# A change to a kernel

A Trainium2 kernel in raw Bass. Each change is traced through the code before it is run; then its result is given, and at the end why.

## The inputs

The reference program's inputs, by name, type and shape:

~~~text
x: float32 [32, 64, 128]
ctx_1024: float32 [32, 1601, 128]
L0_xattn_Wq: float32 [128, 128]
L0_xattn_bq: float32 [128]
L0_xattn_Wk: float32 [128, 128]
L0_xattn_bk: float32 [128]
L0_xattn_Wv: float32 [128, 128]
L0_xattn_bv: float32 [128]
L0_xattn_Wo: float32 [128, 128]
L0_attn_w_qkv: float32 [128, 384]
L0_attn_b_qkv: float32 [384]
L0_attn_a_q: float32 [8, 16]
L0_attn_b_q: float32 [16, 8]
L0_attn_a_v: float32 [8, 16]
L0_attn_b_v: float32 [16, 8]
L0_attn_w_proj: float32 [128, 128]
L0_attn_b_proj: float32 [128]
L0_ffn_gate_w: float32 [8, 128]
L0_ffn_w1: float32 [8, 512, 128]
L0_ffn_w2: float32 [8, 128, 512]
L0_ffn_w3: float32 [8, 512, 128]
~~~

## The kernel

This version passes the check below. Parts that the changes do not touch are left out, as marked.

~~~python
from contextlib import ExitStack
import concourse.bass as bass
from concourse import mybir
import numpy as np
F32 = mybir.dt.float32
BF16 = mybir.dt.bfloat16
U32 = mybir.dt.uint32
ALU = mybir.AluOpType
ACT = mybir.ActivationFunctionType
AX = mybir.AxisListType
B, N, C = 32, 64, 128
M = 1601
H, D = 16, 8
T = B * N
TILES = T // 128
PAIRS = H // 2
GROUPS = 2
GP = PAIRS // GROUPS
MT = -(-M // 128)
MPAD = MT * 128
LAST_ROWS = M - 128 * (MT - 1)
K_PART = [0, 0, 0, 1, 1, 2]
Q_PART = [0, 1, 2, 0, 1, 0]
SLOTS = len(K_PART)
ROWS = SLOTS * 2 * D
CUTS = [(0, 402), (402, 400), (802, 400), (1202, 399)]
NCUT = len(CUTS)
UC = GP * NCUT
S1_AT = [1, 1, 1, 2, 1, 1, 1, 2, 1, 1, 1, 2, 1]
S1_AHEAD = UC // 2
M_AT = 8
K_AT = {2: 0, 4: 1, 7: 2, 9: 3}
KMID_AT = {5: 0, 7: 1, 10: 2, 12: 3}
V_AT = {0: 0, 2: 1, 4: 2, 6: 3}
QST_AT = 3
Y_AT = 10
S2_BACK = [[2, 2, 5] + [3] * (MT - 3), [3] * MT]
VT = 4
NV = -(-MT // VT)
EXPERTS, HID, TOPK = 8, 512, 2
HT = HID // 128
CHUNK = 512
CHUNKS = T // CHUNK
CT = CHUNK // 128
EPS = 1e-5
SCALE = float(D) ** -0.5
LORA = 2.0
R = 16
LN_STEPS = 3 + TILES // 4
QUARTERS = TILES // 4
QW = T // QUARTERS
VS = 2 * D + 1
SUM_ROWS = [16 + n % 16 for n in range(32)]
N_SW = 14
FIRST, LAST = 1, B // 2 - 3
INS = {
    "x": (T, C), "ctxT": (B, C, M), "WqT": (C, C), "WkT": (C, C), "WvT": (C, C), "WoP": (128, GROUPS, 2, C), "WoT": (C, C),
    "bq": (C, 1), "bk": (C, 1), "bv": (C, 128), "wqT": (C, C), "wk": (C, C), "wvT": (C, C),
    "sbq": (C, 1), "sbk": (C, 1), "sbv": (C, 128), "aqT": (R, C), "bbq": (R, C), "avT": (R, C), "bbv": (R, C),
    "Wp": (C, C), "query_heads": (128, 2), "bp": (1, C), "gateT": (C, EXPERTS), "W1T": (C, EXPERTS, HID),
    "W3T": (C, EXPERTS, HID), "W2T": (128, EXPERTS, HT, C),
    "ident": (128, 128), "head_rows": (128, 2), "head_block": (128, 128), "iota": (128, EXPERTS),
}
class Batch:
    def __init__(self, i, off):
        self.i, self.off = i, off
    def __add__(self, k):
        return Batch(self.i, self.off + k)
    def __sub__(self, k):
        return Batch(self.i, self.off - k)
def parity(b):
    return (b if isinstance(b, int) else b.off) % 2
def value(b):
    return b if isinstance(b, int) else b.i * 2 + b.off
def count(f, b):
    if isinstance(b, int):
        return f(b)
    slope = f(b.off + 2 * FIRST + 2) - f(b.off + 2 * FIRST)
    return b.i * slope + (f(b.off + 2 * FIRST) - slope * FIRST)
def uses():
    out = [("v", 0, c) for c in range(NV)] + [("m", 0, 0)]
    for b in range(B):
        for g in range(GROUPS):
            for s in range(MT):
                if s == M_AT and (g == 0 or b + 1 < B):
                    out.append(("m", b + g, 1 - g))
                if g == 1 and s == Y_AT and b:
                    out.append(("y", b - 1, 0))
                if g == 1 and s in V_AT and b + 1 < B:
                    out.append(("v", b + 1, V_AT[s]))
    out.append(("y", B - 1, 0))
    return out
ORDER = uses()
USE = {u: n for n, u in enumerate(ORDER)}
def perceiver(nc, t, out):
    ctx = ExitStack()
    scope = ExitStack()
    def sb(name, shape, dt=F32, where=ctx):
        return where.enter_context(nc.sbuf_tensor(name, shape, dt))
    def sem(name):
        return ctx.enter_context(nc.semaphore(name))
    def wait(eng, s, v):
        if not isinstance(v, int) or v > 0:
            eng.wait_ge(s, v)
    with ctx:
# ... lines 106 to 115 left out
        BQ, BK, SBQ, SBK, SBV, SBQ2 = (biases[:, n:n + 1] for n in range(6))
        WqT, WkT, WvT = (sb(n, [128, 128]) for n in ("WqT_sb", "WkT_sb", "WvT_sb"))
# ... lines 118 to 120 left out
        Kst = sb("Kst", [128, 2, PAIRS, MPAD], BF16, scope)
        Kpart = sb("Kpart", [128, 2, 3, M], BF16, scope)
        Krest = sb("Krest", [128, 2, CUTS[0][1]], F32, scope)
        V = sb("V", [128, 2, MT, PAIRS, 32], F32, scope)
        P = sb("P", [128, MT + 1, 512], F32, scope)
        ctxT = sb("ctxT_sb", [128, 2, M], F32, scope)
        Qst = sb("Qst", [128, 2, GROUPS, GP, 128], BF16, scope)
        mxc = sb("mxc", [128, 2, GP, NCUT], F32, scope)
# ... lines 129 to 131 left out
        O = sb("O", [128, 2, 128], F32, scope)
# ... lines 133 to 144 left out
        iota = sb("iota_sb", [128, EXPERTS])
# ... lines 146 to 165 left out
        nmp2 = sb("nmp2", [128, 2, 16, 3], BF16, scope2)
        rden2 = sb("rden2", [128, PAIRS, 2], F32, scope2)
        rdm2 = sb("rdm2", [128, PAIRS, 2, 2], F32, scope2)
        On2 = sb("On2", [128, 2, C], F32, scope2)
        OT2 = sb("OT2", [128, 128], F32, scope2)
        scope2.close()
        gs = sb("gs", [128, TILES, 8])
        top = sb("top", [128, TILES, 8])
        topi = sb("topi", [128, TILES, 8], U32)
        topf = sb("topf", [128, TILES, 8])
        tw = sb("tw", [128, 4, TILES])
        comb = sb("comb", [128, TILES, EXPERTS])
        comb2 = sb("comb2", [128, TILES, EXPERTS])
        sil = sb("sil", [128, 2, CHUNK])
        hT = sb("hT", [128, 2, HT, CHUNK])
        acc = sb("acc", [128, 2, CT, C])
        out_t = sb("out_t", [128, 2, CT, C])
        ps = ctx.enter_context(nc.psum_tensor("ps", [128, 8, 512], F32))
        psS1 = ps[:, 0:2, :]
        psS2 = ps[:, 2:5, :]
        psK = ps[:, 5, :]
        psO = ps[:, 6, :]
        psM = ps[:, 7, :]
        load = sem("load")
        w_in = sem("w_in")
        sw_in = sem("sw_in")
        fw_in = sem("fw_in")
        made = sem("made")
        pads = sem("pads")
        ctx_in = [sem(f"ctx_in{n}") for n in range(2)]
        kst_in = [[sem(f"kst_in{n}{g}") for g in range(GROUPS)] for n in range(2)]
        qst_in = sem("qst_in")
        s1_done = sem("s1_done")
        s2_done = sem("s2_done")
        av_done = sem("av_done")
        k_full = sem("k_full")
        bank_full = sem("bank_full")
        exp_done = sem("exp_done")
        kf_done = sem("kf_done")
        khi_done = sem("khi_done")
        max_rows = sem("max_rows")
        max_done = sem("max_done")
        nm_chain = sem("nm_chain")
        o_read = sem("o_read")
        den_done = sem("den_done")
        norm_done = sem("norm_done")
        qst_done = sem("qst_done")
        krest_done = sem("krest_done")
        kmid_done = sem("kmid_done")
        klo_done = sem("klo_done")
        kd_in = [sem(f"kd_in{n}") for n in range(2)]
        qd_in = sem("qd_in")
        bo_pe = sem("bo_pe")
        bo_done = sem("bo_done")
        v_done = sem("v_done")
        x1_done = sem("x1_done")
        ln_stat = sem("ln_stat")
        ln_std = sem("ln_std")
# ... lines 224 to 253 left out
        g_chain = sem("g_chain")
# ... lines 255 to 262 left out
        def wait_alone(eng, s, v):
            v = v if isinstance(v, int) else eng.snap(eng.to_reg(v))
            eng.wait_ge(load, 16)
            wait(eng, s, v)
        N_LOAD, N_W = 4, 7
        kd = nc.dram_tensor("k_parts", (2, 3, 128, M), BF16, kind="Internal").ap()
        sd = nc.dram_tensor("self_parts", (2, 3, 128, T), BF16, kind="Internal").ap()
        qd = nc.dram_tensor("q_parts", (3, 128, T), BF16, kind="Internal").ap()
        block = ctx.enter_context(nc.Block())
        def over_batches(eng, body):
            for b in range(2 * FIRST):
                body(b)
            with eng.Fori(FIRST, LAST + 1) as i:
                for off in range(2):
                    body(Batch(i, off))
            for b in range(2 * LAST + 2, B):
                body(b)
        def there(b, lo, hi):
            return lo <= b < hi if isinstance(b, int) else True
        def units(b, g):
            return lambda k, add: count(lambda n: k * (2 * n + g) + add, b)
        def neighbour(b, g, k):
            n = g + k
            return b + n // 2, n % 2
        def exists(j):
            return not isinstance(j, int) or 0 <= j < TILES
        def over_pairs(eng, body):
            reads_stacks = eng in (nc.vector, nc.gpsimd)
            body(0, 0)
            with eng.Fori(0, QUARTERS - 1) as i:
                if reads_stacks:
                    eng.wait_ge(stack_in, i * (32 * SLOTS) + 64 * SLOTS)
                for k in range(1, 5):
                    body(i * 4 + k, k % 2)
            for j in range(TILES - 3, TILES):
                body(j, j % 2)
        def s1_chunks(b, g):
            return [(*neighbour(b, g, 1), n) for n in range(S1_AHEAD, UC)] + \
                   [(*neighbour(b, g, 2), n) for n in range(S1_AHEAD)]
        @block.sync
        def _(sp):
# ... lines 304 to 307 left out
            sp.dma_start(WqT[:], t["WqT"]).then_inc(w_in, 16)
            sp.dma_start(WkT[:], t["WkT"]).then_inc(w_in, 16)
            sp.dma_start(BK, t["bk"]).then_inc(w_in, 16)
            sp.dma_start(ctxT[:, 0, :], t["ctxT"][0]).then_inc(ctx_in[0], 16)
            sp.dma_start(ctxT[:, 1, :], t["ctxT"][1]).then_inc(ctx_in[1], 16)
            sp.dma_start(WvT[:], t["WvT"]).then_inc(w_in, 16)
            sp.dma_start(WoP[:], t["WoP"]).then_inc(w_in, 16)
            sp.dma_start(bvc[:], t["bv"]).then_inc(w_in, 16)
            sp.dma_start(WoT[:], t["WoT"]).then_inc(w_in, 16)
            def stack_all(s0, d0, parts, part_of, dst, done):
                for part in range(3):
                    sp.wait_ge(split, s0 + [1, 3, 4][part])
                    sp.dma_start(qd[part], parts[:, part, :]).then_inc(qd_in, 16)
                    sp.wait_ge(qd_in, 16 * (d0 + part + 1))
                    for s in range(SLOTS):
                        if part_of[s] == part:
                            sp.dma_start(dst[16 * s:16 * s + 16, :, :],
                                         qd[part].rearrange("(p r) t -> r p t", r=16)).then_inc(done, 16)
            stack_all(0, 0, qparts0, Q_PART, Qall, qst_in)
            def parts_out(b):
                for c, (at, w) in enumerate(CUTS):
                    wait_alone(sp, klo_done, count(lambda n: NCUT * n + c + 1, b))
                    sp.dma_start(kd[parity(b)].rearrange("k r m -> r k m")[:, :, at:at + w],
                                 Kpart[:, parity(b), :, at:at + w]).then_inc(kd_in[parity(b)], 16)
                wait_alone(sp, kd_in[parity(b)], count(lambda n: 16 * NCUT * (n // 2 + 1), b))
            def k_stack(b, g):
                if there(b, 2, B):
                    wait_alone(sp, s2_done, count(lambda n: MT * (2 * (n - 2) + g + 1), b))
                for s in range(SLOTS):
                    sp.dma_start(Kst[16 * s:16 * s + 16, parity(b), GP * g:GP * g + GP, 0:M],
                                 kd[parity(b), K_PART[s], 64 * g:64 * g + 64].rearrange("(p r) m -> r p m", r=16))\
                      .then_inc(kst_in[parity(b)][g], 16)
            def context(b):
                wait_alone(sp, bank_full, count(lambda n: 1 + USE["v", n, NV - 1], b - 2))
                sp.dma_start(ctxT[:, parity(b), :],
                             t["ctxT"][bass.ds(value(b), 1)].rearrange("o c m -> (o c) m"))\
                  .then_inc(ctx_in[parity(b)], 16)
            parts_out(0)
            for g in range(GROUPS):
# ... lines 347 to 351 left out
            def batch(b):
                if there(b, 0, B - 2):
                    parts_out(b + 2)
                    k_stack(b + 2, 0)
                if there(b, 0, B - 3):
                    context(b + 3)
                if there(b, 0, B - 2):
                    k_stack(b + 2, 1)
            over_batches(sp, batch)
            sp.wait_ge(x1_done, B)
            for n, name in enumerate(("wqT", "wk", "wvT")):
                sp.dma_start(lw[:, n, :], t[name]).then_inc(sw_in, 16)
# ... lines 364 to 396 left out
        def _(pool):
            for n in range(2):
                nc.gpsimd.memset(Kst[96:99, n, :, :], 1.0).then_inc(pads, 1)
                pool.wait_ge(pads, 2 * n + 1)
                nc.gpsimd.memset(Kst[0:96, n, :, M:MPAD], 0.0).then_inc(pads, 1)
                pool.wait_ge(pads, 2 * n + 2)
            pool.wait_ge(ln_tr, TILES // 4)
# ... lines 404 to 406 left out
            def k_parts(b, c):
                at, w = CUTS[c]
                done = count(lambda n: NCUT * n + c + 1, b)
                pool.wait_ge(kf_done, done)
                nc.gpsimd.tensor_tensor(Krest[:, c % 2, 0:w], Krest[:, c % 2, 0:w], Kpart[:, parity(b), 0, at:at + w],
                                        ALU.subtract).then_inc(krest_done, 1)
                pool.wait_ge(kmid_done, done)
                nc.gpsimd.tensor_tensor(Kpart[:, parity(b), 2, at:at + w], Krest[:, c % 2, 0:w],
                                        Kpart[:, parity(b), 1, at:at + w], ALU.subtract).then_inc(klo_done, 1)
                pool.wait_ge(klo_done, done)
            def divide(b, g):
                pool.wait_ge(den_done, units(b, g)(2, 2))
                nc.gpsimd.tensor_tensor(On[:, g, :], O[:, g, :], den[:, g, :], ALU.mult).then_inc(norm_done, 1)
                pool.wait_ge(norm_done, units(b, g)(1, 1))
            for b in range(2):
                for c in range(NCUT):
                    k_parts(b, c)
            def batch(b):
                if there(b, 1, B):
                    divide(b - 1, 0)
                if there(b, 0, B - 2):
                    for c in range(NCUT):
                        k_parts(b + 2, c)
                if there(b, 1, B):
                    divide(b - 1, 1)
            over_batches(pool, batch)
            for g in range(GROUPS):
                divide(B - 1, g)
            pool.wait_ge(x1_done, B)
            nc.gpsimd.memset(Vall[:].rearrange("p a b c d -> p (a b c d)"), 0.0).then_inc(pads, 1)
            pool.wait_ge(pads, 7)
# ... lines 438 to 446 left out
            def key_stack(j, par):
                wait(pool, b_kst, j)
                if not isinstance(j, int) or j >= 2:
                    pool.wait_ge(b_s2, j - 1)
                nc.gpsimd.tensor_copy(K2st[0:ROWS, par, :, :], Kall[0:ROWS, :, bass.ds(j * 128, 128)])\
                  .then_inc(b_kst, 1)
            def pair(j, par):
                if exists(j + 3):
                    key_stack(j + 3, 1 - par)
# ... lines 456 to 461 left out
        def _(pe):
            mm = nc.tensor.matmul
            def turn_tiles(k, xn):
                for q in range(TILES // 4):
                    pe.wait_ge(ln_stat, LN_STEPS * k + 3 + q + 1)
                    for j in range(4):
                        last = nc.tensor.transpose(ps[:, q % 4, 128 * j:128 * j + 128], xn[:, 4 * q + j, :], ident[:])
                    last.then_inc(ln_tr, 1)
            turn_tiles(0, xn0)
            pe.wait_ge(w_in, 16 * N_W)
            for q in range(4):
                pe.wait_ge(ln_ev, q + 1)
                mm(ps[:, 4 + q, :], WqT[:], xnT0[:, 512 * q:512 * q + 512], start=True, stop=True).then_inc(proj, 1)
            def bank(kind, b, c):
                some = b if isinstance(b, int) else b.off + 2 * FIRST
                if USE[kind, some, c] == 0:
                    return
                last, bb, cc = ORDER[USE[kind, some, c] - 1]
                read, of_batch = {"v": (v_done, NV), "m": (max_rows, GROUPS), "y": (x1_done, 1)}[last]
                pe.wait_ge(read, count(lambda n: of_batch * (n + bb - some) + cc + 1, b))
            def k_chunk(b, c):
                at, w = CUTS[c]
                wait(pe, kf_done, count(lambda n: NCUT * n + c, b))
                if c == 0:
                    pe.wait_ge(ctx_in[parity(b)], count(lambda n: 16 * (n // 2 + 1), b))
                mm(psK[:, 0:w], WkT[:], ctxT[:, parity(b), at:at + w], start=True, stop=True).then_inc(k_full, 1)
            def v_chunk(b, c):
                bank("v", b, c)
                if c == 0:
                    pe.wait_ge(ctx_in[parity(b)], count(lambda n: 16 * (n // 2 + 1), b))
                for m in range(VT * c, min(VT * c + VT, MT)):
                    w = 128 if m < MT - 1 else LAST_ROWS
                    last = mm(psM[0:w, 128 * (m - VT * c):128 * (m - VT * c) + 128],
                              ctxT[:, parity(b), 128 * m:128 * m + w], WvT[:], start=True, stop=True)
                last.then_inc(bank_full, 1)
            def s1(b, g, n):
                u = units(b, g)
                j, c = divmod(n, NCUT)
                at, w = CUTS[c]
                if n == 0:
                    pe.wait_ge(qst_done, u(1, 1))
                    pe.wait_ge(kst_in[parity(b)][g], count(lambda k: 16 * SLOTS * (k // 2 + 1), b))
                wait(pe, max_done, u(UC, n - 1))
                mm(psS1[:, n % 2, 0:w], Qst[0:ROWS, parity(b), g, j, :], Kst[0:ROWS, parity(b), GP * g + j, at:at + w],
                   start=True, stop=True).then_inc(s1_done, 1)
            def max_to_rows(b, g):
                bank("m", b, g)
                pe.wait_ge(nm_chain, units(b, g)(5, 5))
                for j in range(GP):
                    last = mm(psM[96:99, 128 * j:128 * j + 128], nmp[:, g, j, :], identb[:], start=True, stop=True)
                last.then_inc(bank_full, 1)
            def s2(b, g, m):
                u = units(b, g)
                if m == 0:
                    pe.wait_ge(max_rows, u(1, 1))
                wait(pe, exp_done, u(MT, m + 1 - S2_BACK[g][m]))
                for j in range(GP):
                    last = mm(psS2[:, (m + g) % 3, 128 * j:128 * j + 128],
                              Kst[0:ROWS + 3, parity(b), GP * g + j, 128 * m:128 * m + 128],
                              Qst[0:ROWS + 3, parity(b), g, j, :], start=True, stop=True)
                last.then_inc(s2_done, 1)
            def av(b, g, m):
                u = units(b, g)
                if m == 0:
                    pe.wait_ge(v_done, count(lambda n: NV * (n + 1), b))
                    wait(pe, o_read, u(1, 0))
                pe.wait_ge(exp_done, u(MT, m + 1))
                w = 128 if m < MT - 1 else LAST_ROWS
                for j in range(GP):
                    last = mm(psO[32 * j:32 * j + 32, 0:128], V[0:w, parity(b), m, GP * g + j, :],
                              P[0:w, m, 128 * j:128 * j + 128], start=(m == 0), stop=(m == MT - 1))
                last.then_inc(av_done, 1)
            def project_out(b):
                bank("y", b, 0)
                pe.wait_ge(norm_done, units(b, 1)(1, 1))
                r = N * parity(b)
                for g in range(GROUPS):
                    for h in range(2):
                        last = mm(psM[r:r + N, 0:C], On[:, g, N * h:N * h + N], WoP[:, g, h, :],
                                  start=(g == 0 and h == 0), stop=(g == 1 and h == 1))
                last.then_inc(bank_full, 1)
            pe.wait_ge(proj_ev, 4)
            mm(ps[:, 4, 0:128], bvc[:], WoT[:], start=True, stop=True).then_inc(bo_pe, 1)
            for b in range(2):
                for c in range(NCUT):
# ... lines 547 to 576 left out
            def batch(b):
                for g in range(GROUPS):
                    step(b, g)
# ... lines 580 to 585 left out
            mm(ps[:, 4, 0:128], lora[:, 0, :], lora[:, 1, :], start=True, stop=True)
            mm(ps[:, 5, 0:128], lora[:, 2, :], lora[:, 3, :], start=True, stop=True).then_inc(lora_pe, 1)
            pe.wait_ge(lora_ev, 4)
            mm(ps[:, 6, 0:128], lw[:, 0, :], lw[:, 5, :], start=True, stop=True)
            mm(ps[:, 6, 128:256], lw[:, 2, :], lw[:, 6, :], start=True, stop=True)
            mm(ps[:, 6, 256:384], lw[:, 6, :], sbvc[:], start=True, stop=True)
            mm(ps[:, 6, 384:386], lw[:, 5, :], biases[:, 2:4], start=True, stop=True).then_inc(lora_pe, 1)
            pe.wait_ge(lora_ev, 8)
            mm(ps[:, 7, 0:128], bv2[:], Wp[:], start=True, stop=True).then_inc(lora_pe, 1)
            for q in range(QUARTERS):
                pe.wait_ge(ln_ev, 4 + max(q, 1) + 1)
                for w in range(2):
                    if q >= 2:
                        pe.wait_ge(f_done, 2 * (q - 2) + w + 1)
                    mm(ps[:, [4, 0][q % 2] + w, :], lw[:, 3 if w == 0 else 1, :], xnT1[:, QW * q:QW * q + QW],
                       start=True, stop=True).then_inc(p_full, 1)
                if q == 1:
                    pe.wait_ge(lora_ev, 9)
# ... lines 604 to 610 left out
            def scores_for_max(j, par):
                pe.wait_ge(b_st, j + 1)
                pe.wait_ge(b_kst, j + 1)
                if not isinstance(j, int) or j:
                    pe.wait_ge(b_rows, j * 2 - 1)
                for e in range(2):
                    for p in range(PAIRS):
                        last = mm(ps[:, e, N * p:N * p + N], Q2st[0:ROWS, par, e, p, :],
                                  K2st[0:ROWS, par, p, N * e:N * e + N], start=True, stop=True)
                last.then_inc(b_s1, 1)
            def rows_of_max(j, par):
                pe.wait_ge(b_chain, j * 5 + 5)
                wait(pe, b_rows, j * 2)
                for e in (1, 0):
                    for p in range(PAIRS):
                        last = mm(ps[96:99, 2 * (1 - e) + p // 4, 128 * (p % 4):128 * (p % 4) + 128],
                                  nmp2[:, par, PAIRS * e + p, :], identb[:], start=True, stop=True)
                    last.then_inc(b_nm, 1)
            def shifted_scores(j, par):
                pe.wait_ge(b_rows, j * 2 + 2)
                wait(pe, b_exp, j)
                for e in range(2):
                    for p in range(PAIRS):
                        last = mm(ps[N * e:N * e + N, 4 + p // 4, 128 * (p % 4):128 * (p % 4) + 128],
                                  K2st[0:ROWS + 3, par, p, N * e:N * e + N], Q2st[0:ROWS + 3, par, e, p, :],
                                  start=True, stop=True)
                last.then_inc(b_s2, 1)
            def values(j, par):
                pe.wait_ge(b_exp, j + 1)
                wait(pe, b_ot, j)
                for p in range(PAIRS):
                    last = mm(ps[:, 6, 2 * VS * p:2 * VS * (p + 1)], P2[:, par, p, :],
                              Vall[:, bass.ds(j, 1), p, :, :].rearrange("q o e k -> q (o e k)"), start=True, stop=True)
                last.then_inc(b_av, 1)
            def turn_outputs(j):
                pe.wait_ge(b_norm, j * 3 + 3)
                for e in range(2):
                    last = mm(ps[:, 6, 384 + N * e:384 + N * e + N], On2[:, e, :], fold[:], start=True, stop=True)
                last.then_inc(b_t, 1)
            def outputs(j):
                pe.wait_ge(b_ot, j + 1)
                wait(pe, b_x, j)
                mm(ps[:, 7, 0:C], OT2[:], Wp[:], start=True, stop=True).then_inc(b_y, 1)
            pe.wait_ge(f_done, 2 * QUARTERS)
            pe.wait_ge(vals, QUARTERS)
# ... lines 656 to 661 left out
            def pair(j, par):
                if exists(j + 2):
                    scores_for_max(j + 2, par)
                if exists(j + 1):
                    shifted_scores(j + 1, 1 - par)
                values(j, par)
                if exists(j + 2):
                    rows_of_max(j + 2, par)
                if exists(j - 1):
                    outputs(j - 1)
                turn_outputs(j)
# ... lines 673 to 679 left out
            last.then_inc(g_pe, 1)
            pe.wait_ge(g_chain, 1)
            def hidden(q, e, m):
                n = q * (EXPERTS * HT) + (HT * e + m)
                if not isinstance(n, int) or n >= 2:
                    pe.wait_ge(h_done, n - 1)
                x_q = xnT1[:, bass.ds(q * CHUNK, CHUNK)]
                mm(ps[:, m % 2, :], W1T[:, e, 128 * m:128 * m + 128], x_q, start=True, stop=True)
                mm(ps[:, 2 + m % 2, :], W3T[:, e, 128 * m:128 * m + 128], x_q, start=True, stop=True).then_inc(h_pe, 1)
            def expert_out(q, e):
                n = q * EXPERTS + e
                pe.wait_ge(h_done, n * HT + HT)
                if not isinstance(n, int) or n >= 2:
                    pe.wait_ge(y_done, n - 1)
                for k in range(CT):
                    for m in range(HT):
                        last = mm(ps[:, 5 + e % 2, 128 * k:128 * k + 128], hT[:, e % 2, m, 128 * k:128 * k + 128],
                                  W2T[:, e, m, :], start=(m == 0), stop=(m == HT - 1))
                last.then_inc(y_pe, 1)
            def chunk(q, before):
                for e in range(EXPERTS):
                    for m in range(HT):
                        hidden(q, e, m)
                        if m == 1:
                            if e:
                                expert_out(q, e - 1)
                            elif before is not None:
                                expert_out(before, EXPERTS - 1)
            chunk(0, None)
            with pe.Fori(1, CHUNKS) as q:
                chunk(q, q - 1)
            expert_out(CHUNKS - 1, EXPERTS - 1)
        @block.scalar
        def _(act):
            def deviations(k):
                act.wait_ge(ln_stat, LN_STEPS * k + 2)
                nc.scalar.activation(std[:], mv[:, :, 1], ACT.Sqrt, bias=eps[:, 0:1]).then_inc(ln_std, 1)
            def evacuate(k, xnT):
                for q in range(TILES // 4):
                    act.wait_ge(ln_tr, k * (TILES // 4) + q + 1)
                    nc.scalar.activation(xnT[:, 512 * q:512 * q + 512], ps[:, q, :], ACT.Copy).then_inc(ln_ev, 1)
            deviations(0)
            evacuate(0, xnT0)
            def k_in(b, c):
                at, w = CUTS[c]
                if c == 0 and there(b, 2, B):
                    act.wait_ge(kd_in[parity(b)], count(lambda n: 16 * NCUT * (n // 2), b))
                act.wait_ge(k_full, count(lambda n: NCUT * n + c + 1, b))
                nc.scalar.activation(Kpart[:, parity(b), 0, at:at + w], psK[:, 0:w], ACT.Identity,
                                     bias=BK).then_inc(khi_done, 1)
                wait(act, klo_done, count(lambda n: NCUT * n + c - 1, b))
                nc.scalar.activation(Krest[:, c % 2, 0:w], psK[:, 0:w], ACT.Identity, bias=BK).then_inc(kf_done, 1)
            def v_in(b, c):
                n = min(VT, MT - VT * c)
                w = 128 if c < NV - 1 else LAST_ROWS
                act.wait_ge(bank_full, count(lambda k: USE["v", k, c] + 1, b))
                nc.scalar.activation(V[0:w, parity(b), VT * c:VT * c + n, :, 0:16],
                                     psM[0:w, 0:128 * n].rearrange("p (m a k) -> p m a k", a=PAIRS, k=16),
                                     ACT.Copy).then_inc(v_done, 1)
            def exp(b, g, m):
                u = units(b, g)
                act.wait_ge(s2_done, u(MT, m + 1))
                wait(act, av_done, u(MT, m + 1 - MT))
                nc.scalar.activation(P[:, m, :], psS2[:, (m + g) % 3, :], ACT.Exp).then_inc(exp_done, 1)
            def rows(b, g):
                act.wait_ge(bank_full, count(lambda n: USE["m", n, g] + 1, b))
                act.wait_ge(qst_done, units(b, g)(1, 1))
                nc.scalar.activation(Qst[96:99, parity(b), g, :, :], psM[96:99, :].rearrange("p (j q) -> p j q", j=GP),
                                     ACT.Copy).then_inc(max_rows, 1)
            act.wait_ge(w_in, 16 * N_W)
            for b in range(2):
                for c in range(NCUT):
                    k_in(b, c)
            act.wait_ge(pads, 6)
            for c in range(NV):
                v_in(0, c)
            rows(0, 0)
            act.wait_ge(qst_in, 16 * SLOTS)
            def batch(b):
                for g in range(GROUPS):
                    for m in range(MT):
                        exp(b, g, m)
                        if g == 0 and m in K_AT and there(b, 0, B - 2):
                            k_in(b + 2, K_AT[m])
                        if g == 1 and m in V_AT and there(b, 0, B - 1):
                            v_in(b + 1, V_AT[m])
                        nxt = neighbour(b, g, 1)
                        if m == M_AT + 1 and there(nxt[0], 0, B):
                            rows(*nxt)
            over_batches(act, batch)
            deviations(1)
            evacuate(1, xnT1)
            for q in range(QUARTERS):
                for w in range(2):
                    act.wait_ge(p_full, 3 * q + w + 1)
                    if q >= 2:
                        act.wait_ge(sd_in, 32 * (q - 1))
                    some = ps[:, [4, 0][q % 2] + w, :]
                    bias, scale = ((SBQ2, SCALE), (SBK, 1.0))[w]
                    nc.scalar.activation(qkparts[:, q % 2, w, 0, :], some, ACT.Identity, bias=bias, scale=scale)\
                      .then_inc(hi_done, 1)
                    nc.scalar.activation(qk[:, q % 2, w, :], some, ACT.Identity, bias=bias, scale=scale)\
                      .then_inc(f_done, 1)
                if q == 0:
                    act.wait_ge(pads, 9)
                act.wait_ge(p_full, 3 * q + 3)
                for e in range(2):
                    last = nc.scalar.activation(
# ... lines 788 to 790 left out
            def rows_in(j, par):
                for n, e in enumerate((1, 0)):
                    act.wait_ge(b_nm, j * 2 + n + 1)
                    nc.scalar.activation(Q2st[96:99, par, e, :, :],
                                         ps[96:99, 2 * n:2 * n + 2, :].rearrange("p a (b q) -> p (a b) q", b=4),
                                         ACT.Copy).then_inc(b_rows, 1)
            def exponentials(j, par):
                act.wait_ge(b_s2, j + 1)
                if not isinstance(j, int) or j > 1:
                    act.wait_ge(b_av, j - 1)
                nc.scalar.activation(P2[:, par].rearrange("p a b -> p (a b)"),
                                     ps[:, 4:6, :].rearrange("p a b -> p (a b)"), ACT.Exp).then_inc(b_exp, 1)
            def turned(j):
                act.wait_ge(b_t, j + 1)
                nc.scalar.activation(OT2[:], ps[:, 6, 384:512], ACT.Copy).then_inc(b_ot, 1)
            rows_in(0, 0)
            exponentials(0, 0)
            rows_in(1, 1)
            def pair(j, par):
                if exists(j + 1):
                    exponentials(j + 1, 1 - par)
                if exists(j + 2):
                    rows_in(j + 2, par)
                turned(j)
            over_pairs(act, pair)
            deviations(2)
            evacuate(2, xnT1)
            act.wait_ge(g_chain, 4)
            nc.scalar.activation(tw[:, 1, :], tw[:, 0, :], ACT.Exp).then_inc(g_exp, 1)
            def silu(q, e, m):
                n = q * (EXPERTS * HT) + (HT * e + m)
                act.wait_ge(h_pe, n + 1)
                if not isinstance(n, int) or n >= 2:
                    act.wait_ge(h_done, n - 1)
                nc.scalar.activation(sil[:, m % 2, :], ps[:, m % 2, :], ACT.Silu).then_inc(h_sil, 1)
            def chunk(q):
                for e in range(EXPERTS):
                    for m in range(HT):
                        silu(q, e, m)
# ... lines 830 to 833 left out
        def _(dve):
# ... lines 835 to 838 left out
            def normalise(k, xn):
# ... lines 840 to 850 left out
                for m in range(TILES):
                    last = v.tensor_scalar(xn[:, m, :], x_all[:, m, :], mv[:, m, 0:1], rstd[:, m:m + 1],
                                           ALU.subtract, ALU.mult)
                    if m % 4 == 3:
                        last.then_inc(ln_stat, 1)
            def project_and_split(n0, s0, bias, scale, qf, parts):
                for q in range(4):
                    dve.wait_ge(proj, n0 + q + 1)
                    v.tensor_scalar(qf[:, 512 * q:512 * q + 512], ps[:, 4 + q, :], bias, scale,
                                    ALU.add, ALU.mult).then_inc(proj_ev, 1)
                dve.wait_ge(proj_ev, n0 + 4)
                v.tensor_copy(parts[:, 0, :], qf).then_inc(split, 1)
# ... lines 863 to 867 left out
                v.tensor_tensor(parts[:, 2, :], qf, parts[:, 1, :], ALU.subtract).then_inc(split, 1)
            normalise(0, xn0)
            project_and_split(0, 0, BQ, SCALE, qf0, qparts0)
            def k_mid(b, c):
                at, w = CUTS[c]
                dve.wait_ge(krest_done, count(lambda n: NCUT * n + c + 1, b))
                v.tensor_copy(Kpart[:, parity(b), 1, at:at + w], Krest[:, c % 2, 0:w]).then_inc(kmid_done, 1)
            def query_stack(b, g):
                u = units(b, g)
                wait(dve, s2_done, u(MT, -3 * MT))
                for h in range(2):
                    last = v.tensor_scalar(Qst[0:ROWS, parity(b), g, :, N * h:N * h + N],
                                           Qall[0:ROWS, GP * g:GP * g + GP, bass.ds(value(b) * N, N)],
                                           head_rows[0:ROWS, h:h + 1], None, ALU.mult)
                last.then_inc(qst_done, 1)
            def chunk_max(b, g, n):
                j, c = divmod(n, NCUT)
                dve.wait_ge(s1_done, units(b, g)(UC, n + 1))
                v.tensor_reduce(mxc[:, g, j, c:c + 1], psS1[:, n % 2, 0:CUTS[c][1]], AX.X, ALU.max)\
                 .then_inc(max_done, 1)
            def split_max(b, g):
                u = units(b, g)
                dve.wait_ge(max_done, u(UC, UC))
                v.tensor_reduce(nmf[:, g, :], mxc[:, g, :, :], AX.X, ALU.max, negate=True).then_inc(nm_chain, 1)
                dve.wait_ge(nm_chain, u(5, 1))
                v.tensor_copy(nmp[:, g, :, 0], nmf[:, g, :]).then_inc(nm_chain, 1)
                dve.wait_ge(nm_chain, u(5, 2))
                v.tensor_tensor(nmf[:, g, :], nmf[:, g, :], nmp[:, g, :, 0], ALU.subtract).then_inc(nm_chain, 1)
                dve.wait_ge(nm_chain, u(5, 3))
                v.tensor_copy(nmp[:, g, :, 1], nmf[:, g, :]).then_inc(nm_chain, 1)
                dve.wait_ge(nm_chain, u(5, 4))
                v.tensor_tensor(nmp[:, g, :, 2], nmf[:, g, :], nmp[:, g, :, 1], ALU.subtract).then_inc(nm_chain, 1)
            def read_out(b, g):
                dve.wait_ge(av_done, units(b, g)(MT, MT))
                v.tensor_copy(O[:, g, :], psO[:, 0:128]).then_inc(o_read, 1)
            def sums_up(b, g):
                u = units(b, g)
                wait_alone(dve, o_read, u(1, 1))
                v.stream_shuffle(den[:, g, :], O[:, g, :], SUM_ROWS).then_inc(den_done, 1)
                dve.wait_ge(den_done, u(2, 1))
                v.reciprocal(den[:, g, :], den[:, g, :]).then_inc(den_done, 1)
            def residual(b):
                dve.wait_ge(bank_full, count(lambda n: USE["y", n, 0] + 1, b))
                r = N * parity(b)
                m = bass.ds(value(b - parity(b)) // 2, 1) if isinstance(b, int) else bass.ds(b.i + b.off // 2, 1)
                x = x_all[r:r + N, m, :].rearrange("p o c -> p (o c)")
                v.tensor_tensor(x, psM[r:r + N, 0:C], x, ALU.add).then_inc(x1_done, 1)
            dve.wait_ge(bo_pe, 1)
            v.tensor_copy(bo[:], ps[:, 4, 0:128]).then_inc(bo_done, 1)
# ... lines 917 to 951 left out
            def batch(b):
                for g in range(GROUPS):
                    step(b, g)
# ... lines 955 to 958 left out
            residual(B - 1)
            dve.wait_ge(x1_done, B)
            normalise(1, xn1)
            dve.wait_ge(sw_in, 16 * N_SW)
            dve.wait_ge(lora_pe, 1)
            for n in range(2):
                v.tensor_tensor(lw[:, 8 + n, :], ps[:, 4 + n, 0:128], lw[:, 7, :], ALU.mult).then_inc(lora_ev, 1)
            dve.wait_ge(lora_ev, 2)
            for n in range(2):
                v.scalar_tensor_tensor(lw[:, 5 + n, :], lw[:, 8 + n, :], LORA, ident[:],
                                       ALU.mult, ALU.add).then_inc(lora_ev, 1)
            dve.wait_ge(lora_pe, 2)
            v.tensor_copy(lw[:, 3, :], ps[:, 6, 0:128]).then_inc(lora_ev, 1)
            v.tensor_copy(lw[:, 4, :], ps[:, 6, 128:256]).then_inc(lora_ev, 1)
            v.tensor_copy(bv2[:], ps[:, 6, 256:384]).then_inc(lora_ev, 1)
            v.tensor_scalar(SBQ2, ps[:, 6, 384:385], SCALE, None, ALU.mult).then_inc(lora_ev, 1)
            v.tensor_tensor(fold[:], ident[:, 0:N], ident[:, N:2 * N], ALU.add)
            dve.wait_ge(lora_pe, 3)
# ... lines 977 to 987 left out
            def stacks(j, par):
                if not isinstance(j, int) or j >= 2:
                    dve.wait_ge(b_s2, j - 1)
                for e in range(2):
                    for h in range(2):
                        last = v.tensor_scalar(Q2st[0:ROWS, par, e, :, N * h:N * h + N],
                                               Qall[0:ROWS, :, bass.ds(j * 128 + N * e, N)],
                                               head_rows[0:ROWS, h:h + 1], None, ALU.mult)
                last.then_inc(b_st, 1)
            def maxima(j, par):
                dve.wait_ge(b_s1, j + 1)
                v.tensor_reduce(nmf2[:, par, :], ps[:, 0:2, :].rearrange("p e (a m) -> p (e a) m", m=N), AX.X,
                                ALU.max, negate=True).then_inc(b_chain, 1)
                dve.wait_ge(b_chain, j * 5 + 1)
                v.tensor_copy(nmp2[:, par, :, 0], nmf2[:, par, :]).then_inc(b_chain, 1)
# ... lines 1003 to 1009 left out
            def normalised(j):
# ... lines 1011 to 1014 left out
                v.tensor_tensor(rdm2[:].rearrange("q p e h -> q (p e) h"),
                                rden2[:].rearrange("q p e -> q (p e)").unsqueeze(2).broadcast_to((128, 2 * PAIRS, 2)),
                                qheads[:].unsqueeze(1).broadcast_to((128, 2 * PAIRS, 2)), ALU.mult).then_inc(b_norm, 1)
                dve.wait_ge(b_norm, j * 3 + 2)
                for e in range(2):
# ... lines 1020 to 1023 left out
            def residual_sum(j):
                dve.wait_ge(b_y, j + 1)
                x = x_all[:, bass.ds(j, 1), :].rearrange("p o c -> p (o c)")
                v.tensor_tensor(x, x, ps[:, 7, 0:C], ALU.add).then_inc(b_x, 1)
# ... lines 1028 to 1034 left out
            def pair(j, par):
                if exists(j + 2):
                    maxima(j + 2, par)
                if exists(j + 3):
                    stacks(j + 3, 1 - par)
                normalised(j)
                if exists(j - 1):
                    residual_sum(j - 1)
# ... lines 1043 to 1047 left out
            dve.wait_ge(g_pe, 1)
            v.tensor_copy(gs[:].rearrange("p a b -> p (a b)"), ps[:, 4, 0:8 * TILES]).then_inc(g_chain, 1)
            dve.wait_ge(g_chain, 1)
            for m in range(TILES):
                last = v.max(top[:, m, :], gs[:, m, :])
            last.then_inc(g_chain, 1)
            dve.wait_ge(g_chain, 2)
            for m in range(TILES):
                last = v.max_index(topi[:, m, :], top[:, m, :], gs[:, m, :])
            last.then_inc(g_chain, 1)
            dve.wait_ge(g_chain, 3)
            v.tensor_copy(topf[:], topi[:])
            v.tensor_tensor(tw[:, 0, :], top[:, :, 1], top[:, :, 0], ALU.subtract).then_inc(g_chain, 1)
            dve.wait_ge(g_exp, 1)
            v.tensor_scalar(tw[:, 2, :], tw[:, 1, :], 1.0, None, ALU.add).then_inc(g_chain, 1)
            dve.wait_ge(g_chain, 5)
            v.reciprocal(tw[:, 2, :], tw[:, 2, :]).then_inc(g_chain, 1)
            dve.wait_ge(g_chain, 6)
            v.tensor_tensor(tw[:, 3, :], tw[:, 1, :], tw[:, 2, :], ALU.mult).then_inc(g_chain, 1)
            dve.wait_ge(g_chain, 7)
            for m in range(TILES):
                v.tensor_scalar(comb[:, m, :], iota[:], topf[:, m, 0:1], tw[:, 2, m:m + 1], ALU.is_equal, ALU.mult)
                last = v.tensor_scalar(comb2[:, m, :], iota[:], topf[:, m, 1:2], tw[:, 3, m:m + 1],
                                       ALU.is_equal, ALU.mult)
            last.then_inc(g_chain, 1)
            dve.wait_ge(g_chain, 8)
            v.tensor_tensor(comb[:], comb[:], comb2[:], ALU.add).then_inc(g_chain, 1)
            dve.wait_ge(g_chain, 9)
            def hidden(q, e, m):
                n = q * (EXPERTS * HT) + (HT * e + m)
                dve.wait_ge(h_sil, n + 1)
                if not isinstance(n, int) or n >= 2 * HT:
                    dve.wait_ge(y_pe, q * EXPERTS + e - 1)
                v.tensor_tensor(hT[:, e % 2, m, :], ps[:, 2 + m % 2, :], sil[:, m % 2, :], ALU.mult).then_inc(h_done, 1)
            def add_expert(q, e):
                n = q * EXPERTS + e
                dve.wait_ge(y_pe, n + 1)
                if isinstance(n, int):
                    wait(dve, y_done, n)
                else:
                    dve.wait_ge(y_done, n)
                for k in range(CT):
                    w = comb[:, bass.ds(q * CT + k, 1), e:e + 1].rearrange("p o e -> p (o e)")
                    before = x_all[:, bass.ds(q * CT + k, 1), :].rearrange("p o c -> p (o c)") if e == 0 else \
                        acc[:, (e + 1) % 2, k, :]
                    last = v.scalar_tensor_tensor(acc[:, e % 2, k, :], ps[:, 5 + e % 2, 128 * k:128 * k + 128], w,
                                                  before, ALU.mult, ALU.add)
                last.then_inc(y_done, 1)
            def finish(q, par):
                add_expert(q, EXPERTS - 1)
                dve.wait_ge(y_done, q * EXPERTS + EXPERTS)
                wait(dve, o_out[par], 16 * (q // 2))
                v.tensor_copy(out_t[:, par], acc[:, (EXPERTS - 1) % 2]).then_inc(o_done, 1)
            def chunk_with(q, before, par):
                for e in range(EXPERTS):
                    for m in range(HT):
                        hidden(q, e, m)
                        if m == 1:
                            if e:
                                add_expert(q, e - 1)
                            elif before is not None:
                                finish(before, par)
# ... lines 1110 to 1112 left out
def kernel(**inputs):
# ... lines 1114 to 1116 left out
    xa, at, ff = "L0_xattn_", "L0_attn_", "L0_ffn_"
    def by_pair(w):
        o = np.zeros((GP, 32, GROUPS, 2, C), w.dtype)
        w = w.reshape(GROUPS, GP, 2, D, C)
        for h in range(2):
            o[:, D * h:D * h + D, :, h, :] = w[:, :, h].transpose(1, 2, 0, 3)
        return o.reshape(128, GROUPS, 2, C)
    wqkv, bqkv = g[at + "w_qkv"], g[at + "b_qkv"].reshape(3, C, 1)
    rows = np.arange(128)
    f = np.float32
    arrays = {
        "x": g["x"].reshape(T, C), "ctxT": g["ctx_1024"].transpose(0, 2, 1),
        "WqT": g[xa + "Wq"].T, "WkT": g[xa + "Wk"].T, "WvT": g[xa + "Wv"].T, "WoP": by_pair(g[xa + "Wo"].T),
        "bq": g[xa + "bq"].reshape(C, 1), "bk": g[xa + "bk"].reshape(C, 1), "bv": np.tile(g[xa + "bv"].reshape(C, 1), (1, 128)), "WoT": g[xa + "Wo"].T,
        "wqT": wqkv[:, 0:C].T, "wk": wqkv[:, C:2 * C], "wvT": wqkv[:, 2 * C:].T,
        "sbq": bqkv[0], "sbk": bqkv[1], "sbv": np.tile(bqkv[2], (1, 128)),
        "aqT": np.tile(g[at + "a_q"].T, (1, H)), "bbq": np.tile(g[at + "b_q"], (1, H)),
        "avT": np.tile(g[at + "a_v"].T, (1, H)), "bbv": np.tile(g[at + "b_v"], (1, H)),
# ... lines 1135 to 1139 left out
        "iota": np.tile(np.arange(EXPERTS, dtype=f), (128, 1)),
# ... lines 1141 to 1143 left out
    for name, shape in INS.items():
        arrays[name] = np.ascontiguousarray(arrays[name])
        assert arrays[name].shape == shape, name
        t[name] = nc.dram_tensor("in_" + name, shape, F32, kind="ExternalInput").ap()
    out = nc.dram_tensor("out", (T, C), F32, kind="ExternalOutput").ap()
# ... lines 1149 to 1152 left out
~~~

## The check

Each version is built for the chip and then run in the instruction-level simulator with its race detector on. The run must end, and the outputs must be finite and agree with the reference within bounds. A version can fail by a data race, a semaphore race, a deadlock, NaN or inf, wrong values, a read of memory that it has not written, or a refusal by the build. The simulator fills memory that was never written with NaN and refuses most reads of bytes that still belong to an earlier tile.

## Change 1, to the kernel above

~~~diff
--- before.py
+++ after.py
@@ -32,6 +32,8 @@
 K_AT = {2: 0, 4: 1, 7: 2, 9: 3}
 KMID_AT = {5: 0, 7: 1, 10: 2, 12: 3}
 V_AT = {0: 0, 2: 1, 4: 2, 6: 3}
+S1_BANK = [0, 1, 2] * (UC // 3) + [1]
+S1_BACK = [next(k for k in range(1, UC) if S1_BANK[n - k] == S1_BANK[n]) for n in range(UC)]
 QST_AT = 3
 Y_AT = 10
 S2_BACK = [[2, 2, 5] + [3] * (MT - 3), [3] * MT]
@@ -78,10 +80,12 @@
     slope = f(b.off + 2 * FIRST + 2) - f(b.off + 2 * FIRST)
     return b.i * slope + (f(b.off + 2 * FIRST) - slope * FIRST)
 def uses():
-    out = [("v", 0, c) for c in range(NV)] + [("m", 0, 0)]
+    out = [("k", b, c) for b in range(2) for c in range(NCUT)] + [("v", 0, c) for c in range(NV)] + [("m", 0, 0)]
     for b in range(B):
         for g in range(GROUPS):
             for s in range(MT):
+                if g == 0 and s in K_AT and b + 2 < B:
+                    out.append(("k", b + 2, K_AT[s]))
                 if s == M_AT and (g == 0 or b + 1 < B):
                     out.append(("m", b + g, 1 - g))
                 if g == 1 and s == Y_AT and b:
@@ -181,9 +185,8 @@
         acc = sb("acc", [128, 2, CT, C])
         out_t = sb("out_t", [128, 2, CT, C])
         ps = ctx.enter_context(nc.psum_tensor("ps", [128, 8, 512], F32))
-        psS1 = ps[:, 0:2, :]
-        psS2 = ps[:, 2:5, :]
-        psK = ps[:, 5, :]
+        psS1 = ps[:, 0:3, :]
+        psS2 = ps[:, 3:6, :]
         psO = ps[:, 6, :]
         psM = ps[:, 7, :]
         load = sem("load")
@@ -198,7 +201,6 @@
         s1_done = sem("s1_done")
         s2_done = sem("s2_done")
         av_done = sem("av_done")
-        k_full = sem("k_full")
         bank_full = sem("bank_full")
         exp_done = sem("exp_done")
         kf_done = sem("kf_done")
@@ -477,14 +479,14 @@
                 if USE[kind, some, c] == 0:
                     return
                 last, bb, cc = ORDER[USE[kind, some, c] - 1]
-                read, of_batch = {"v": (v_done, NV), "m": (max_rows, GROUPS), "y": (x1_done, 1)}[last]
+                read, of_batch = {"k": (kf_done, NCUT), "v": (v_done, NV), "m": (max_rows, GROUPS), "y": (x1_done, 1)}[last]
                 pe.wait_ge(read, count(lambda n: of_batch * (n + bb - some) + cc + 1, b))
             def k_chunk(b, c):
                 at, w = CUTS[c]
-                wait(pe, kf_done, count(lambda n: NCUT * n + c, b))
+                bank("k", b, c)
                 if c == 0:
                     pe.wait_ge(ctx_in[parity(b)], count(lambda n: 16 * (n // 2 + 1), b))
-                mm(psK[:, 0:w], WkT[:], ctxT[:, parity(b), at:at + w], start=True, stop=True).then_inc(k_full, 1)
+                mm(psM[:, 0:w], WkT[:], ctxT[:, parity(b), at:at + w], start=True, stop=True).then_inc(bank_full, 1)
             def v_chunk(b, c):
                 bank("v", b, c)
                 if c == 0:
@@ -501,8 +503,8 @@
                 if n == 0:
                     pe.wait_ge(qst_done, u(1, 1))
                     pe.wait_ge(kst_in[parity(b)][g], count(lambda k: 16 * SLOTS * (k // 2 + 1), b))
-                wait(pe, max_done, u(UC, n - 1))
-                mm(psS1[:, n % 2, 0:w], Qst[0:ROWS, parity(b), g, j, :], Kst[0:ROWS, parity(b), GP * g + j, at:at + w],
+                wait(pe, max_done, u(UC, n + 1 - S1_BACK[n]))
+                mm(psS1[:, S1_BANK[n], 0:w], Qst[0:ROWS, parity(b), g, j, :], Kst[0:ROWS, parity(b), GP * g + j, at:at + w],
                    start=True, stop=True).then_inc(s1_done, 1)
             def max_to_rows(b, g):
                 bank("m", b, g)
@@ -724,11 +726,11 @@
                 at, w = CUTS[c]
                 if c == 0 and there(b, 2, B):
                     act.wait_ge(kd_in[parity(b)], count(lambda n: 16 * NCUT * (n // 2), b))
-                act.wait_ge(k_full, count(lambda n: NCUT * n + c + 1, b))
-                nc.scalar.activation(Kpart[:, parity(b), 0, at:at + w], psK[:, 0:w], ACT.Identity,
+                act.wait_ge(bank_full, count(lambda n: USE["k", n, c] + 1, b))
+                nc.scalar.activation(Kpart[:, parity(b), 0, at:at + w], psM[:, 0:w], ACT.Identity,
                                      bias=BK).then_inc(khi_done, 1)
                 wait(act, klo_done, count(lambda n: NCUT * n + c - 1, b))
-                nc.scalar.activation(Krest[:, c % 2, 0:w], psK[:, 0:w], ACT.Identity, bias=BK).then_inc(kf_done, 1)
+                nc.scalar.activation(Krest[:, c % 2, 0:w], psM[:, 0:w], ACT.Identity, bias=BK).then_inc(kf_done, 1)
             def v_in(b, c):
                 n = min(VT, MT - VT * c)
                 w = 128 if c < NV - 1 else LAST_ROWS
@@ -759,13 +761,13 @@
                 for g in range(GROUPS):
                     for m in range(MT):
                         exp(b, g, m)
+                        nxt = neighbour(b, g, 1)
+                        if m == M_AT + 1 and there(nxt[0], 0, B):
+                            rows(*nxt)
                         if g == 0 and m in K_AT and there(b, 0, B - 2):
                             k_in(b + 2, K_AT[m])
                         if g == 1 and m in V_AT and there(b, 0, B - 1):
                             v_in(b + 1, V_AT[m])
-                        nxt = neighbour(b, g, 1)
-                        if m == M_AT + 1 and there(nxt[0], 0, B):
-                            rows(*nxt)
             over_batches(act, batch)
             deviations(1)
             evacuate(1, xnT1)
@@ -883,7 +885,7 @@
             def chunk_max(b, g, n):
                 j, c = divmod(n, NCUT)
                 dve.wait_ge(s1_done, units(b, g)(UC, n + 1))
-                v.tensor_reduce(mxc[:, g, j, c:c + 1], psS1[:, n % 2, 0:CUTS[c][1]], AX.X, ALU.max)\
+                v.tensor_reduce(mxc[:, g, j, c:c + 1], psS1[:, S1_BANK[n], 0:CUTS[c][1]], AX.X, ALU.max)\
                  .then_inc(max_done, 1)
             def split_max(b, g):
                 u = units(b, g)
@@ -1065,14 +1067,17 @@
             dve.wait_ge(g_chain, 6)
             v.tensor_tensor(tw[:, 3, :], tw[:, 1, :], tw[:, 2, :], ALU.mult).then_inc(g_chain, 1)
             dve.wait_ge(g_chain, 7)
-            for m in range(TILES):
-                v.tensor_scalar(comb[:, m, :], iota[:], topf[:, m, 0:1], tw[:, 2, m:m + 1], ALU.is_equal, ALU.mult)
-                last = v.tensor_scalar(comb2[:, m, :], iota[:], topf[:, m, 1:2], tw[:, 3, m:m + 1],
-                                       ALU.is_equal, ALU.mult)
+            experts = iota[:].unsqueeze(1).broadcast_to((128, TILES, EXPERTS))
+            for k, (c, w) in enumerate(((comb, 2), (comb2, 3))):
+                last = v.tensor_tensor(c[:], experts, topf[:, :, k:k + 1].broadcast_to((128, TILES, EXPERTS)), ALU.is_equal)
             last.then_inc(g_chain, 1)
             dve.wait_ge(g_chain, 8)
+            for k, (c, w) in enumerate(((comb, 2), (comb2, 3))):
+                last = v.tensor_tensor(c[:], c[:], tw[:, w, :].unsqueeze(2).broadcast_to((128, TILES, EXPERTS)), ALU.mult)
+            last.then_inc(g_chain, 1)
+            dve.wait_ge(g_chain, 9)
             v.tensor_tensor(comb[:], comb[:], comb2[:], ALU.add).then_inc(g_chain, 1)
-            dve.wait_ge(g_chain, 9)
+            dve.wait_ge(g_chain, 10)
             def hidden(q, e, m):
                 n = q * (EXPERTS * HT) + (HT * e + m)
                 dve.wait_ge(h_sil, n + 1)
~~~

### Trace

**1. Hunks in order.**
- New `S1_BANK` and `S1_BACK`: a table of three banks over the 16 chunks of a unit, and the distance back to the previous user of each bank.
- `uses()` gains `("k", b, c)` entries, so `USE`, `ORDER` and every `bank_full` value shift.
- PSUM map: `psS1` becomes banks 0-2 and `psS2` banks 3-5. `psK` goes away, and K chunks use `psM` (bank 7).
- `k_full` is removed.
- `bank()` learns `"k": (kf_done, NCUT)`. `k_chunk` calls it and increments `bank_full`.
- `s1` and `chunk_max` use `S1_BANK[n]`, with a new `max_done` wait.
- `k_in` waits on `bank_full` and reads `psM`.
- The ScalarE `batch` moves `rows` ahead of `k_in`/`v_in` in a slot.
- The gate: 32 small `tensor_scalar` calls become four broadcast `tensor_tensor` calls, and `g_chain` ends at 10.

**2. S1 ring.** `UC = 4*4 = 16`, so `S1_BANK` is 0,1,2 five times and then 1, with length 16. Negative indices in `S1_BANK[n - k]` wrap into the previous unit.
- n=0 (bank 0): indices 15, 14, 13, 12 hold 1, 2, 1, 0, so the distance is 4.
- n=1 (bank 1): index 0 holds 0, index 15 holds 1, distance 2.
- n=2 (bank 2): indices 1, 0, 15, 14 hold 1, 0, 1, 2, distance 4.
- n=3 to 14: distance 3. n=15: indices 14, 13 hold 2, 1, distance 2.

The wait is `u(UC, n + 1 - S1_BACK[n])`, which is the count after chunk `n - back` was reduced. In the first unit n=0,1,2 give -3, 0, -1, which `wait` skips, and n=3 gives 1. In unit 5, n=0 waits for 80-3=77, which is chunk 12 of unit 4, the last user of bank 0. `s1_chunks` runs 8..15 of one unit and then 0..7 of the next, so chunk order is sequential. The reader uses the same table. No bank is overwritten unread.

**3. Bank handover at the prologue.** Banks 0-3 took the transposes. The PE waits `ln_ev` up to 4 before its projections, so all four are evacuated. Banks 4-7 took projections, covered by `pe.wait_ge(proj_ev, 4)`; the first K chunk into bank 7 therefore finds it read. `bo` sits in bank 4, now S2 index 1. `s2` at m=0 waits `max_rows`, which follows `nm_chain` 5, and the VectorE queue, strict FIFO by the Trainium skill, copies `bo` out before that chain. Previously m=2 used bank 4 under the same chain.

**4. Handover at the end.** Do the LayerNorm transposes (banks 0-3) or the LoRA products (4, 5) meet a late S2 read? Each `av` waits `exp_done` for its tile, so after the last `av` the PE has seen every S2 read finish. The last S1 reads precede the `nm_chain` that `max_to_rows` waited for. Both are behind the PE before it issues the LayerNorm transposes.

**5. `psM` order and values.** `ORDER` starts with 8 k's, 4 v's and m(0,0). ScalarE's prologue reads in the same order: `k_in` for two batches, `v_in(0, c)`, `rows(0, 0)`. The PE prologue's printed head loops over `b` and `c`, but its body is left out.
- k(0,0): `USE` 0, returns. k(0,1): `kf_done` 1. v(0,0): previous is k(1,3), `kf_done` 4*1+3+1=8.
- k(2,0): previous is m(0,0), `max_rows` 1. k(3,0): previous is m(1,0), `max_rows` 3.
- k(4,0), loop form: previous is y(0), `x1_done` 1 at n=4, slope 1.
- m(2,1): previous is k(4,2), `kf_done` 4*4+3=19.
- v(3,0): previous is k(4,3), `kf_done` 20.

A steady batch adds 4 k + 2 m + 4 v + 1 y = 11 uses. `count` samples two batches apart, slope 22. The loop covers batches 2 to 27, whose k's reach 29; all exist below 32. Batch 0 lacks a y, but the lowest samples (m(2,0), y(1), k(4,·)) lie past it. Batches 28 to 31 use plain integers, where k's stop after 31. The linear form holds throughout.

**6. Same-slot ties.** k sits at slots 2, 4, 7, 9 of g=0; m at 8; v at 0, 2, 4, 6 and y at 10 of g=1. No two `psM` users share a slot and group, so the order inside a slot cannot contradict `uses()`, given that the PE follows these tables. `step` is left out.

**7. Can the shared bank deadlock?** PE slot 8 of g=0: m waits `kf_done` for k c=2, which ScalarE does in slot 7 after `exp(7)`. That `k_in` waits `klo_done` for c=0, whose `k_mid` VectorE places at slot 5. Before the change, PE slot 9 waited for the same read, so this wait is only a slot earlier.

PE slot 9: k c=3 waits for `max_rows` of the m at slot 8. ScalarE does `rows` in slot 9. With the old order, `k_in(3)` would have waited for a `bank_full` that the PE could not post, a cycle; the moved lines put `rows(*nxt)` first and break it. What remains is that `exp(9)` needs `s2(9)` issued before the slot-9 K chunk. `S2_BACK` of 3 allows S2 to run ahead, but the deciding line is in `step`, which is left out.

**8. Residual in the chain.** k(b+2,0) at slot 2 now waits for the residual of the y issued at slot 10 of the preceding g=1. Formerly the first waiter was m at slot 8. If VectorE reads it in slots 10-12, this clears at once; its place is also in `step`. No printed line puts it later.

**9. Other `psM` details.** Both ScalarE reads of a K chunk precede `kf_done` on a FIFO queue, and `kf_done` rides on the second. K matmuls use `start=True, stop=True`; the Trainium skill says such a start clears bits over the bank, and no accumulation is open there, since `project_out` issues its four together. `rows` reads 512 columns, and `max_to_rows` writes 4*128. ScalarE waits on `bank_full`, incremented by the PE alone, so no other increment can meet it. `context` still waits for v of batch b-2, after the K chunks that read the same `ctxT` half.

**10. The gate.** `iota` becomes [128,16,8] with a zero step, `topf[:, :, k:k+1]` repeats its last dim, and `tw[:, w, :].unsqueeze(2)` likewise. `rdm2` already takes such broadcasts in `tensor_tensor`. All operands are fp32 in SBUF starting at partition 0, so the quadrant hazard is absent. `topf` is written before the op that raises `g_chain` to 4, and 7 is waited for. The comparisons raise it to 8, the products to 9 and the sum to 10, each waited for. `comb` carries no increment of its own, but it precedes `comb2` in the queue. The printed outside waits are 1 (PE) and 4 (ScalarE), both unmoved. The loop names `k, c, w` leave `v` alone. The values equal the old `is_equal` then `mult`.

**11. Weighing.** No printed line yields a race, a bad value or an illegal operand. The riskiest new access is the slot-9 K chunk into `psM` right after the maxima; `bank("k", b, c)` orders it and the moved `rows(*nxt)` frees it. The residue is a possible deadlock in the unseen `step`. The forecast is a pass.

Verdict before the run: it passes the check (chance of passing: 84 in 100).

### Result

The version passed the check.

## Why change 1 passed

A near version deadlocked:

~~~text
DeadlockException: Deadlock detected!
simulate(): machine quiescent with 55 timeline(s) still parked — deadlock:
  core 0 I-1107: parked on SemWait { wait: SyncWait { sync_type: semaphore, id: 120, ant_name: Some("max_rows"), wait_mode: sem_ge_imm, wait_value: Some(2), wait_reg: None }, receive_overhead_ns: 29 }
  core 0 I-1130: parked on Device
~~~

From that version to this one:

~~~diff
--- before.py
+++ after.py
@@ -762,11 +762,11 @@
                     for m in range(MT):
                         exp(b, g, m)
+                        nxt = neighbour(b, g, 1)
+                        if m == M_AT + 1 and there(nxt[0], 0, B):
+                            rows(*nxt)
                         if g == 0 and m in K_AT and there(b, 0, B - 2):
                             k_in(b + 2, K_AT[m])
                         if g == 1 and m in V_AT and there(b, 0, B - 1):
                             v_in(b + 1, V_AT[m])
-                        nxt = neighbour(b, g, 1)
-                        if m == M_AT + 1 and there(nxt[0], 0, B):
-                            rows(*nxt)
             over_batches(act, batch)
             deviations(1)
~~~

The easiest place to break is slot 9 of g=0, where ScalarE has two uses of `psM` to read out, one in `rows` and one in `k_in`. `M_AT + 1` is 9, and `K_AT` also holds 9 for c=3. In `uses()`, m(0,1) has index 16 and k(2,3) has 17. So `bank("k", 2, 3)` makes the PE wait for `max_rows` of 2 before it writes the chunk, and `k_in(2, 3)` waits for `bank_full` of 18.

ScalarE must therefore run `rows(0, 1)` first, and the moved `rows(*nxt)` now stands ahead of `k_in`. In the near version `k_in` came first: ScalarE waited for the PE's 18th increment, while the PE waited for the `max_rows` that only ScalarE's later `rows` could raise.

The message fits: I-1107 is parked on `max_rows` with `wait_value: Some(2)`. It names neither the engine nor the partner. The instruction is likely that `bank` wait, since `s2(0, 1, 0)` waits for the same value.

The kernel before the change had the same ScalarE order, but K chunks had `psK` and `k_full` of their own.

The deciding rule comes from the code: one engine's in-order program must read a shared bank in the order of `ORDER`.

On a chip. No chip run of this version is shown, and a pass in the simulator leaves that open.

The trace in hindsight. Step 7 decided it: it named the cycle that the near version met and the moved line that breaks it.

Step 6 is false for ScalarE: "No two `psM` users share a slot and group". `rows` runs at `M_AT + 1` = 9 and `k_in` for c=3 also at 9; only the issue slots differ. Step 7 put it right. Step 5 lists "m(2,0)" among the lowest samples; the printed `rows(*nxt)` calls in the loop sample m(2,1) and m(3,0) first, and the linear form still holds.

Steps 6, 7 and 8 rested on `step`, which is left out. The pass settles, in the simulator, their doubts about `s2(9)` and the residual's slot.

To carry over. When a buffer with its own bank and semaphore is moved into a bank shared in a fixed order, check within each slot that the reading engine's program order matches that order, because its delayed read slot (`M_AT + 1` here) can coincide with another user's slot.
